# A change to a kernel

A Trainium2 kernel in Tile for eight cores. Each change is traced through the code before it is run; then its result is given, and at the end why.

## The reference

~~~python
import numpy as np
import jax
import jax.numpy as jnp
def _softmax(x, axis=-1):
    return jax.nn.softmax(x, axis=axis)
def _gelu(x):
    return jax.nn.gelu(x, approximate=True)
def _silu(x):
    return jax.nn.silu(x)
def _sigmoid(x):
    return jax.nn.sigmoid(x)
def _layernorm(x, axis=-1, eps=1e-05):
    m = jnp.mean(x, axis=axis, keepdims=True)
    v = jnp.var(x, axis=axis, keepdims=True)
    return (x - m) / jnp.sqrt(v + eps)
def _scatter_add(tgt, idx, src, axis=0):
    return tgt.at[idx].add(src)
def _segment_sum(src, seg, n):
    return jax.ops.segment_sum(src, seg, n)
kernel_name = 'mk_prb_d1_jaxref_r8_962966'
def setup_float32(seed: int=0):
    np.random.seed(seed)
    _w = jnp.asarray
    def _L0_attn_setup():
        import jax, jax.numpy as jnp
        import numpy as np
        import math
        D_MODEL, N_HEADS, D_K, D_C, D_HR = (128, 8, 128, 32, 32)
        B, S = (4, 256)
        key = jax.random.key(0)
        ks = jax.random.split(key, 17)
        def lin(k, fan_in, fan_out):
            lim = 1.0 / math.sqrt(fan_in)
            kw, kb = jax.random.split(k)
            W = jax.random.uniform(kw, (fan_in, fan_out), jnp.float32, -lim, lim)
            b = jax.random.uniform(kb, (fan_out,), jnp.float32, -lim, lim)
            return (W, b)
        W_DQ, b_DQ = lin(ks[0], D_MODEL, D_C)
        W_UQ, b_UQ = lin(ks[1], D_C, N_HEADS * D_K)
        W_DKV, b_DKV = lin(ks[2], D_MODEL, D_C)
        W_UK, b_UK = lin(ks[3], D_C, N_HEADS * D_K)
        W_UV, b_UV = lin(ks[4], D_C, N_HEADS * D_K)
        W_QR, b_QR = lin(ks[5], D_C, N_HEADS * D_HR)
        W_KR, b_KR = lin(ks[6], D_MODEL, D_HR)
        W_O, b_O = lin(ks[7], N_HEADS * D_K, D_MODEL)
        h_t = jax.random.normal(ks[8], (B, S, D_MODEL), jnp.float32)
        return {'h_t': h_t, 'W_DQ': W_DQ, 'b_DQ': b_DQ, 'W_UQ': W_UQ, 'b_UQ': b_UQ, 'W_DKV': W_DKV, 'b_DKV': b_DKV, 'W_UK': W_UK, 'b_UK': b_UK, 'W_UV': W_UV, 'b_UV': b_UV, 'W_QR': W_QR, 'b_QR': b_QR, 'W_KR': W_KR, 'b_KR': b_KR, 'W_O': W_O, 'b_O': b_O}
    _L0_attn_in = _L0_attn_setup()
    def _L0_ffn_setup():
        import jax, jax.numpy as jnp
        import numpy as np
        B, S, D, E, F, TOP_K = (4, 256, 128, 8, 512, 2)
        key = jax.random.key(0)
        k0, k1, k2, k3 = jax.random.split(key, 4)
        init = lambda k, shape, fan: (jax.random.normal(k, shape, jnp.float32) / np.sqrt(fan)).astype(jnp.float32)
        return {'x': jax.random.normal(k0, (B, S, D), jnp.float32), 'gate_w': init(k1, (D, E), D), 'w1': init(k2, (E, D, F), D), 'b1': jnp.zeros((E, F), jnp.float32), 'w2': init(k3, (E, F, D), F), 'b2': jnp.zeros((E, D), jnp.float32)}
    _L0_ffn_in = _L0_ffn_setup()
    _d = {'L0_attn_h_t': _L0_attn_in['h_t'], 'L0_attn_W_DQ': _L0_attn_in['W_DQ'], 'L0_attn_b_DQ': _L0_attn_in['b_DQ'], 'L0_attn_W_UQ': _L0_attn_in['W_UQ'], 'L0_attn_b_UQ': _L0_attn_in['b_UQ'], 'L0_attn_W_DKV': _L0_attn_in['W_DKV'], 'L0_attn_b_DKV': _L0_attn_in['b_DKV'], 'L0_attn_W_UK': _L0_attn_in['W_UK'], 'L0_attn_b_UK': _L0_attn_in['b_UK'], 'L0_attn_W_UV': _L0_attn_in['W_UV'], 'L0_attn_b_UV': _L0_attn_in['b_UV'], 'L0_attn_W_QR': _L0_attn_in['W_QR'], 'L0_attn_b_QR': _L0_attn_in['b_QR'], 'L0_attn_W_KR': _L0_attn_in['W_KR'], 'L0_attn_b_KR': _L0_attn_in['b_KR'], 'L0_attn_W_O': _L0_attn_in['W_O'], 'L0_attn_b_O': _L0_attn_in['b_O'], 'L0_ffn_gate_w': _L0_ffn_in['gate_w'], 'L0_ffn_w1': _L0_ffn_in['w1'], 'L0_ffn_b1': _L0_ffn_in['b1'], 'L0_ffn_w2': _L0_ffn_in['w2'], 'L0_ffn_b2': _L0_ffn_in['b2']}
    _x0 = _d['L0_attn_h_t']
    _d['L0_attn_h_t'] = jax.random.normal(jax.random.fold_in(jax.random.key(0), 1), (4, 1024, 128), dtype=_x0.dtype)
    del _x0
    return _d
def reference_float32(L0_attn_h_t, L0_attn_W_DQ, L0_attn_b_DQ, L0_attn_W_UQ, L0_attn_b_UQ, L0_attn_W_DKV, L0_attn_b_DKV, L0_attn_W_UK, L0_attn_b_UK, L0_attn_W_UV, L0_attn_b_UV, L0_attn_W_QR, L0_attn_b_QR, L0_attn_W_KR, L0_attn_b_KR, L0_attn_W_O, L0_attn_b_O, L0_ffn_gate_w, L0_ffn_w1, L0_ffn_b1, L0_ffn_w2, L0_ffn_b2):
    def _L0_attn_ref(h_t, W_DQ, b_DQ, W_UQ, b_UQ, W_DKV, b_DKV, W_UK, b_UK, W_UV, b_UV, W_QR, b_QR, W_KR, b_KR, W_O, b_O):
        import jax, jax.numpy as jnp
        import numpy as np
        import math
        D_MODEL, N_HEADS, D_K, D_C, D_HR = (128, 8, 128, 32, 32)
        B, S = (4, 256)
        b, s, _ = h_t.shape
        c_q = h_t @ W_DQ + b_DQ
        c_kv = h_t @ W_DKV + b_DKV
        q_c = (c_q @ W_UQ + b_UQ).reshape(b, s, N_HEADS, D_K).transpose(0, 2, 1, 3)
        k_c = (c_kv @ W_UK + b_UK).reshape(b, s, N_HEADS, D_K).transpose(0, 2, 1, 3)
        v_c = (c_kv @ W_UV + b_UV).reshape(b, s, N_HEADS, D_K).transpose(0, 2, 1, 3)
        q_r = (c_q @ W_QR + b_QR).reshape(b, s, N_HEADS, D_HR).transpose(0, 2, 1, 3)
        k_r = (h_t @ W_KR + b_KR)[:, None, :, :]
        k_r = jnp.broadcast_to(k_r, (b, N_HEADS, s, D_HR))
        q = jnp.concatenate([q_c, q_r], axis=-1)
        k = jnp.concatenate([k_c, k_r], axis=-1)
        scale = 1.0 / math.sqrt(D_K + D_HR)
        scores = jnp.einsum('bhsd,bhtd->bhst', q, k) * scale
        attn = jax.nn.softmax(scores, axis=-1)
        o = jnp.einsum('bhst,bhtd->bhsd', attn, v_c)
        o = o.transpose(0, 2, 1, 3).reshape(b, s, N_HEADS * D_K)
        return o @ W_O + b_O
    def _L0_ffn_ref(x, gate_w, w1, b1, w2, b2):
        import jax, jax.numpy as jnp
        import numpy as np
        B, S, D, E, F, TOP_K = (4, 256, 128, 8, 512, 2)
        b, s, d = x.shape
        e = gate_w.shape[1]
        xf = x.reshape(-1, d)
        t = xf.shape[0]
        logits = xf @ gate_w
        top_w, top_idx = jax.lax.top_k(logits, TOP_K)
        top_w = jax.nn.softmax(top_w.astype(jnp.float32), axis=-1).astype(x.dtype)
        combine = jnp.zeros((t, e), x.dtype).at[jnp.arange(t)[:, None], top_idx].add(top_w)
        h = jax.nn.gelu(jnp.einsum('td,edf->tef', xf, w1) + b1, approximate=False)
        y = jnp.einsum('tef,efd->ted', h, w2) + b2
        out = jnp.einsum('ted,te->td', y, combine)
        return out.reshape(b, s, d)
    x = L0_attn_h_t
    xn = _layernorm(x, axis=-1)
    x = x + _L0_attn_ref(xn, L0_attn_W_DQ, L0_attn_b_DQ, L0_attn_W_UQ, L0_attn_b_UQ, L0_attn_W_DKV, L0_attn_b_DKV, L0_attn_W_UK, L0_attn_b_UK, L0_attn_W_UV, L0_attn_b_UV, L0_attn_W_QR, L0_attn_b_QR, L0_attn_W_KR, L0_attn_b_KR, L0_attn_W_O, L0_attn_b_O) + _L0_ffn_ref(xn, L0_ffn_gate_w, L0_ffn_w1, L0_ffn_b1, L0_ffn_w2, L0_ffn_b2)
    return x
_drawn_inputs = setup_float32
def setup_float32(seed=0):
    import zlib
    import numpy as np
    out = dict(_drawn_inputs(seed))
    spreads = {'L0_ffn_b1': (0.0, 0.8), 'L0_ffn_b2': (0.0, 0.72)}
    factors = {'L0_attn_W_DQ': 8.0,
     'L0_attn_b_DQ': 8.0,
     'L0_attn_W_UQ': 8.0,
     'L0_attn_b_UQ': 8.0,
     'L0_attn_W_DKV': 8.0,
     'L0_attn_b_DKV': 4.722,
     'L0_attn_W_UK': 8.0,
     'L0_attn_b_UK': 64.0,
     'L0_attn_W_UV': 3.744,
     'L0_attn_W_QR': 8.0,
     'L0_attn_b_QR': 8.0,
     'L0_attn_W_KR': 8.0,
     'L0_attn_b_KR': 64.0,
     'L0_attn_b_O': 19.569,
     'L0_attn_b_UV': 6.191}
    for name, (base, spread) in spreads.items():
        noise = np.random.default_rng([zlib.crc32(name.encode()), seed]).standard_normal(out[name].shape)
        drawn = base * np.exp(spread * noise) if base else spread * noise
        out[name] = jnp.asarray(drawn.astype(out[name].dtype))
    for name, factor in factors.items():
        out[name] = (out[name] * factor).astype(out[name].dtype)
    return out
def setup_inputs():
    return {k: jnp.asarray(v).astype(jnp.bfloat16) for k, v in setup_float32(0).items()}
def reference(**inputs):
    out = reference_float32(**{k: v.astype(jnp.float32) for k, v in inputs.items()})
    return jax.tree.map(lambda v: v.astype(jnp.bfloat16), out)
~~~

## The kernel

This version passes the check below.

~~~python
import concourse.bass as bass
import concourse.tile as tile
from concourse import mybir
from concourse.masks import make_identity
F32 = mybir.dt.float32
BF = mybir.dt.bfloat16
FP16 = mybir.dt.float16
AF = mybir.ActivationFunctionType
ALU = mybir.AluOpType
AX = mybir.AxisListType
EN = mybir.EngineType
NH = 8
MSC = 64.0
BIG = 3.0e38
N1 = 12
S1_SLOTS = (3, 4, 5, 6, 7, 8, 9, 11, 13, 15)
def input_shard_spec():
    return {"L0_attn_h_t": (("core_a", "core_b"), None, None)}
def kernel(tc, ins, outs):
    nc = tc.nc
    with (
        tc.sbuf_pool(name="cst", bufs=1) as cst,
        tc.sbuf_pool(name="wrk", bufs=1) as wrk,
        tc.psum_pool(name="ps", bufs=1) as ps,
        tc.manual_schedule(engines={EN.PE, EN.Activation, EN.DVE, EN.Pool, EN.SP}),
    ):
        body(tc, nc, ins, outs[0], cst, wrk, ps)
def body(tc, nc, ins, out, cst, wrk, ps):
    x = ins["L0_attn_h_t"]
    W = {k[8:]: v for k, v in ins.items() if k.startswith("L0_attn_") and k != "L0_attn_h_t"}
    G = {k[7:]: v for k, v in ins.items() if k.startswith("L0_ffn_")}
    def row(v):
        return v[:].rearrange("(o n) -> o n", o=1)
    def big():
        return ps.tile([128, 2, 512], F32, name="big", tag="big", bufs=2)
    def sp(dt=F32):
        return ps.tile([128, 2, 512 if dt == F32 else 1024], dt, name="sp", tag="sp", bufs=2)
    nc.scalar.preload_act_table(AF.Sqrt)
    xa = cst.tile([128, 8, 128], BF, name="xa")
    uqk = cst.tile([65, 1024], BF, name="uqk")
    wk = cst.tile([128, 64], BF, name="wk")
    wqr = cst.tile([33, 256], BF, name="wqr")
    wdq = cst.tile([128, 128], BF, name="wdq")
    cqbb = cst.tile([128, 1], BF, name="cqbb")
    gw = cst.tile([128, 8], BF, name="gw")
    w1 = cst.tile([128, 8, 512], BF, name="w1")
    w2 = cst.tile([128, 8, 4, 128], BF, name="w2")
    b1r = cst.tile([8, 512], BF, name="b1r")
    b2c = cst.tile([33, 128], FP16, name="b2c")
    b2r = cst.tile([8, 128], BF, name="b2r")
    uv = cst.tile([32, 1024], BF, name="uv")
    wo = cst.tile([128, 8, 128], BF, name="wo")
    buvr = cst.tile([8, 128], BF, name="buvr")
    bdkv = cst.tile([128, 1], BF, name="bdkv")
    bo = cst.tile([1, 128], BF, name="bo")
    idb = cst.tile([128, 128], BF, name="idb")
    idh = cst.tile([128, 128], FP16, name="idh")
    idm = cst.tile([128, 128], BF, name="idm")
    nc.gpsimd.dma_start(out=wqr[0:32, :], in_=W["W_QR"][:, :])
    nc.gpsimd.dma_start(out=uqk[32:33, :], in_=row(W["b_UQ"]))
    make_identity(nc, idb[:])
    nc.gpsimd.memset(cqbb[:], 0.0)
    nc.gpsimd.memset(wdq[:], 0.0)
    nc.scalar.dma_start(out=uqk[0:32, :], in_=W["W_UQ"][:, :])
    nc.scalar.dma_start(out=uqk[33:65, :], in_=W["W_UK"][:, :])
    pid = nc.sync.partition_id()
    half = pid % 2
    xf = x[0]
    nc.sync.dma_start(out=xa[:, 0:4, :], in_=xf[bass.ds(half * 512, 512), :].rearrange("(p t) d -> p t d", p=128))
    nc.sync.dma_start(out=xa[:, 4:8, :], in_=xf[bass.ds((1 - half) * 512, 512), :].rearrange("(p t) d -> p t d", p=128))
    nc.sync.dma_start(out=wk[:, 0:32], in_=W["W_DKV"][:, :])
    nc.sync.dma_start(out=wk[:, 32:64], in_=W["W_KR"][:, :])
    nc.gpsimd.dma_start(out=wqr[32:33, :], in_=row(W["b_QR"]))
    nc.gpsimd.dma_start(out=b1r[:], in_=G["b1"][:, :])
    nc.gpsimd.dma_start(out=wdq[:, 0:32], in_=W["W_DQ"][:, :])
    for r in (0, 64):
        nc.gpsimd.dma_start(out=cqbb[r : r + 32, :], in_=W["b_DQ"][:].rearrange("(n o) -> n o", o=1))
    nc.gpsimd.dma_start(out=gw[:], in_=G["gate_w"][:, :])
    for e in (slice(0, 2), slice(2, 5), slice(5, 8)):
        nc.sync.dma_start(out=w1[:, e, :], in_=G["w1"][e].rearrange("e d f -> d e f"))
        nc.sync.dma_start(out=w2[:, e, :, :], in_=G["w2"][e].rearrange("e (p c) d -> p e c d", p=128))
    nc.sync.dma_start(out=uv[:], in_=W["W_UV"][:, :])
    nc.sync.dma_start(out=wo[:], in_=W["W_O"][:, :].rearrange("(h p) d -> p h d", p=128))
    nc.sync.dma_start(out=buvr[:], in_=W["b_UV"][:].rearrange("(h p) -> h p", p=128))
    nc.sync.dma_start(out=b2r[:], in_=G["b2"][:, :])
    nc.sync.dma_start(out=bo[:], in_=row(W["b_O"]))
    for r in range(4):
        nc.sync.dma_start(out=bdkv[32 * r : 32 * r + 32, :], in_=W["b_DKV"][:].rearrange("(n o) -> n o", o=1))
    gts = cst.tile([64, 8, 64], FP16, name="gts")
    nc.vector.memset(gts[:], 0.0)
    combh = cst.tile([128, 4, 33], FP16, name="combh")
    nc.vector.memset(combh[:], 0.0)
    nc.vector.memset(combh[:, :, 32:33], 1.0)
    nc.vector.memset(b2c[:], 0.0)
    nc.vector.tensor_copy(idh[:], idb[:])
    nc.vector.tensor_scalar(idm[:], idb[:], -1.0 / MSC, None, op0=ALU.mult)
    kb = cst.tile([128, 1], F32, name="kb")
    nc.vector.tensor_tensor(kb[:], idb[:, 33:34], idb[:, 97:98], op=ALU.add)
    nc.vector.tensor_scalar(kb[:], kb[:], MSC, None, op0=ALU.mult)
    cqb = cst.tile([128, 1], F32, name="cqb")
    nc.vector.tensor_tensor(cqb[:], idb[:, 32:33], idb[:, 96:97], op=ALU.add)
    mt = cst.tile([128, 16, 128], BF, name="mt")
    nc.vector.memset(mt[:, 0:4, :].rearrange("p a b -> p (a b)"), 0.0)
    cv = cst.tile([128, 8, 33], BF, name="cv")
    eps = cst.tile([128, 1], F32, name="eps")
    nc.vector.memset(eps[:], 1e-5)
    def warm(dst, n):
        for _ in range(n):
            nc.tensor.matmul(dst, lhsT=idb[:], rhs=idb[:], start=True, stop=True, skip_group_check=True)
    xn = cst.tile([128, 8, 128], FP16, name="xn")
    xnT = cst.tile([128, 1024], FP16, name="xnT")
    uqkT = cst.tile([128, 8, 66], BF, name="uqkT")
    wkT = cst.tile([64, 128], BF, name="wkT")
    hk = cst.tile([128, 512], FP16, name="hk")
    b1T = cst.tile([128, 4, 8], F32, name="b1T")
    st6 = cst.tile([128, 8, 6], F32, name="st6")
    mv = cst.tile([128, 8, 2], F32, name="mv")
    rs = cst.tile([128, 8], F32, name="rs")
    nb = cst.tile([128, 8], F32, name="nb")
    def stats(t):
        nc.vector.bn_stats(out=st6[:, t, :], in_=xa[:, t, :])
    def aggr(t):
        nc.vector.bn_aggr(out=mv[:, t, :], in_=st6[:, t, :])
    def std(g):
        q = slice(4 * g, 4 * g + 4)
        nc.scalar.activation(rs[:, q], mv[:, q, 1], AF.Sqrt, bias=eps[:, 0:1])
    def rstd(g):
        q = slice(4 * g, 4 * g + 4)
        nc.vector.reciprocal(rs[:, q], rs[:, q])
    def norm(t):
        nc.vector.tensor_scalar(xn[:, t, :], xa[:, t, :], mv[:, t, 0:1], rs[:, t : t + 1], op0=ALU.subtract, op1=ALU.mult)
    wm = sp()
    warm(wm[:, 0, 0:128], 12)
    pt = sp(BF)
    for h in range(NH):
        nc.tensor.transpose(pt[:, 0, 66 * h : 66 * h + 65], uqk[0:65, h * 128 : (h + 1) * 128], idb[0:65, 0:65])
    warm(wm[:, 0, 0:128], 6)
    ptv = pt[:, 0, 0:528].rearrange("p (h c) -> p h c", h=8)
    nc.scalar.copy(uqkT[:, :, 0:65], ptv[:, :, 0:65])
    for t in range(4):
        stats(t)
    for t in range(4):
        aggr(t)
    std(0)
    gt = big()
    gtv = gt[0:64, 0, 0:272].rearrange("p (h c) -> p h c", h=8)
    for h in range(NH):
        nc.tensor.matmul(gtv[0:32, h, 0:33], lhsT=uqkT[:, h, 33:65], rhs=uqkT[:, h, 0:33], start=True, stop=True, skip_group_check=True)
    for h in range(NH):
        nc.tensor.matmul(gtv[32:64, h, 0:33], lhsT=wqr[0:33, 32 * h : 32 * h + 32], rhs=idb[0:33, 0:33], start=True, stop=True, skip_group_check=True)
    nc.tensor.transpose(pt[0:64, 1, 0:128], wk[:], idb[:])
    nc.scalar.copy(gts[:, :, 0:33], gtv[:, :, 0:33])
    nc.scalar.copy(wkT[:], pt[0:64, 1, 0:128])
    for t in (4, 5):
        stats(t)
    rstd(0)
    stats(6)
    for t in range(4):
        norm(t)
    stats(7)
    for t in range(4, 8):
        aggr(t)
    px = sp(FP16)
    for t in range(2):
        nc.tensor.transpose(px[:, 0, t * 128 : (t + 1) * 128], xn[:, t, :], idh[:])
    nc.tensor.matmul(gt[:, 1, :], lhsT=wkT[:], rhs=gts[:].rearrange("p h c -> p (h c)"), start=True, stop=True)
    for t in range(2, 4):
        nc.tensor.transpose(px[:, 0, t * 128 : (t + 1) * 128], xn[:, t, :], idh[:])
    for c in range(4):
        nc.tensor.transpose(pt[:, 1, 256 + 8 * c : 264 + 8 * c], b1r[:, c:512:4], idb[0:8, 0:8])
    nc.vector.tensor_copy(xnT[:, 0:512], px[:, 0, 0:512])
    std(1)
    nc.scalar.preload_act_table(AF.Gelu)
    nc.scalar.copy(b1T[:].rearrange("p c e -> p (c e)"), pt[:, 1, 256:288])
    nc.scalar.mul(hk[:], gt[:, 1, :], 1.0 / float(160.0) ** 0.5)
    rstd(1)
    norm(4)
    norm(5)
    nc.gpsimd.tensor_copy(wdq[:, 64:96], wdq[:, 0:32])
    nc.gpsimd.tensor_tensor(cqb[:], cqb[:], cqbb[:], op=ALU.add)
    q = slice(6, 8)
    nc.gpsimd.tensor_tensor(nb[:, q], mv[:, q, 0], rs[:, q], op=ALU.mult)
    nc.gpsimd.tensor_scalar(nb[:, q], nb[:, q], -1.0, None, op0=ALU.mult)
    for t in (6, 7):
        nc.gpsimd.tensor_scalar(xn[:, t, :], xa[:, t, :], rs[:, t : t + 1], nb[:, t : t + 1], op0=ALU.mult, op1=ALU.add)
    cq = cst.tile([128, 512], FP16, name="cq")
    kp = cst.tile([128, 4, 1024], FP16, name="kp")
    units = [(st, p) for st in range(4) for p in range(4)]
    pms, qms, pts, ss, us, fin, hts = {}, {}, {}, {}, {}, {}, {}
    def keys_mm(p):
        pk = big()
        for g in range(2):
            nc.tensor.matmul(pk[:, g, :], lhsT=hk[:, p * 128 : (p + 1) * 128], rhs=xnT[:, g * 512 : (g + 1) * 512], start=True, stop=True)
        return pk
    def keys(p):
        pk = keys_mm(p)
        nc.scalar.activation(kp[:, p, :].rearrange("p (g t) -> p g t", g=2), pk[:], AF.Identity, bias=kb[:, 0:1])
    def s1_step(k):
        st, p = units[k // 2]
        g, u = k % 2, k // 2
        s = sp()
        for a in range(2):
            r = slice(64 * a, 64 * a + 64)
            nc.tensor.matmul(s[:, a, :], lhsT=cq[r, st * 128 : (st + 1) * 128], rhs=kp[r, p, g * 512 : (g + 1) * 512], start=True, stop=True)
        if k % 4 == 0:
            pms[u // 2] = wrk.tile([128, 2, 2, 2], F32, name="pm", tag="pm", bufs=4)
        pm = pms[u // 2]
        nc.vector.tensor_reduce(out=pm[:, u % 2, g, :], in_=s[:], axis=AX.X, op=ALU.max)
        if k % 4 == 3:
            nc.vector.tensor_tensor(mt[:, u - 1 : u + 1, 33:128:64], pm[:, :, 0, :], pm[:, :, 1, :], op=ALU.max)
    def caq(i, m):
        pq = m[:, 1, 0:256].rearrange("p (b s) -> p b s", b=2)
        for b in range(2):
            nc.tensor.matmul(pq[:, b, :], lhsT=mt[:, 2 * i + b, :], rhs=idm[:], start=True, stop=True, skip_group_check=True)
        st = i // 2
        qm = wrk.tile([128, 2, 128], FP16, name="qm", tag="qm", bufs=4)
        nc.vector.tensor_tensor(qm[:], pq, cq[:, st * 128 : (st + 1) * 128].unsqueeze(1).to_broadcast([128, 2, 128]), op=ALU.add)
        qms[2 * i], qms[2 * i + 1] = qm[:, 0, :], qm[:, 1, :]
    def up(h):
        e = h // 2
        ph = big()
        for b in range(2):
            c = 2 * (h % 2) + b
            nc.tensor.matmul(ph[:, b, :], lhsT=w1[:, e, c:512:4], rhs=xnT[:, 0:512], start=True, stop=True)
        for b in range(2):
            c = 2 * (h % 2) + b
            ht = wrk.tile([128, 512], BF, name="ht", tag="ht", bufs=14)
            nc.scalar.activation(ht[:], ph[:, b, :], AF.Gelu, bias=b1T[:, c, e : e + 1])
            hts[e, c] = ht
    lg = cst.tile([128, 4, 8], F32, name="lg")
    top = cst.tile([128, 4, 8], F32, name="top")
    sel = cst.tile([128, 4, 8], F32, name="sel")
    mid = cst.tile([128, 4], F32, name="mid")
    comb = cst.tile([128, 4, 8], F32, name="comb")
    combT = cst.tile([33, 512], FP16, name="combT")
    acc = cst.tile([128, 4, 128], F32, name="acc")
    pys = {}
    def down(h):
        e, q = h // 2, 2 * (h % 2)
        py = sp()
        for t in (0, 1):
            for c in range(4):
                nc.tensor.matmul(py[:, 0, 128 * t : 128 * t + 128], lhsT=hts[e, c][:, (q + t) * 128 : (q + t + 1) * 128], rhs=w2[:, e, c, :], start=(c == 0), stop=(c == 3), skip_group_check=True)
        yw = wrk.tile([128, 2, 128], F32, name="yw", tag="yw", bufs=3)
        nc.vector.tensor_tensor(yw[:], py[:, 0, 0:256].rearrange("p (t d) -> p t d", t=2), comb[:, q : q + 2, e].unsqueeze(2).to_broadcast([128, 2, 128]), op=ALU.mult)
        nc.gpsimd.tensor_tensor(acc[:, q : q + 2, :], acc[:, q : q + 2, :], yw[:], op=ALU.add)
    def gate_mm():
        pg = sp()[:, 0, 0:32].rearrange("p (t e) -> p t e", t=4)
        for t in range(4):
            nc.tensor.matmul(pg[:, t, :], lhsT=xnT[:, t * 128 : (t + 1) * 128], rhs=gw[:], start=True, stop=True, skip_group_check=True)
        nc.vector.tensor_copy(lg[:], pg)
    def router_a():
        for t in range(4):
            nc.vector.max(out=top[:, t, :], in_=lg[:, t, :])
        nc.vector.tensor_tensor(mid[:], top[:, :, 0], top[:, :, 1], op=ALU.add)
        nc.vector.memset(top[:, :, 2:8], BIG)
        nc.vector.tensor_scalar(mid[:], mid[:], 0.5, None, op0=ALU.mult)
        for t in range(4):
            nc.vector.match_replace(out=sel[:, t, :], in_to_replace=top[:, t, :], in_values=lg[:, t, :], imm_value=-BIG)
        nc.vector.tensor_tensor(comb[:], lg[:], mid[:].unsqueeze(2).to_broadcast([128, 4, 8]), op=ALU.subtract)
    def router_b():
        nc.scalar.activation(comb[:], comb[:], AF.Tanh)
        nc.gpsimd.tensor_scalar(sel[:], sel[:], -BIG, None, op0=ALU.is_equal)
        nc.gpsimd.tensor_scalar(comb[:], comb[:], 0.5, 0.5, op0=ALU.mult, op1=ALU.add)
        nc.gpsimd.tensor_tensor(comb[:], comb[:], sel[:], op=ALU.mult)
        nc.gpsimd.tensor_copy(combh[:, :, 0:8], comb[:])
    def router_T():
        pcT = sp(FP16)[0:33, 0, 0:512]
        for t in range(4):
            nc.tensor.transpose(pcT[:, t * 128 : (t + 1) * 128], combh[:, t, :], idh[:])
        nc.scalar.copy(combT[:], pcT)
    def values():
        pv = sp()[:, 0, 0:256].rearrange("p (t c) -> p t c", t=8)
        for t in range(8):
            nc.tensor.matmul(pv[:, t, :], lhsT=xnT[:, t * 128 : (t + 1) * 128], rhs=wk[:, 0:32], start=True, stop=True, skip_group_check=True)
        nc.scalar.copy(cv[:, :, 0:32], pv)
    u0 = big()
    q0 = sp()
    def gelu(ph, b, h):
        e, c = h // 2, 2 * (h % 2) + b
        ht = wrk.tile([128, 512], BF, name="ht", tag="ht", bufs=14)
        nc.scalar.activation(ht[:], ph[:, b, :], AF.Gelu, bias=b1T[:, c, e : e + 1])
        hts[e, c] = ht
    nc.tensor.matmul(u0[:, 0, :], lhsT=w1[:, 0, 0:512:4], rhs=xnT[:, 0:512], start=True, stop=True)
    gelu(u0, 0, 0)
    nc.tensor.matmul(q0[:, 0, :], lhsT=wdq[:], rhs=xnT[:, 0:512], start=True, stop=True)
    nc.tensor.matmul(q0[:, 1, :], lhsT=hk[:, 0:128], rhs=xnT[:, 0:512], start=True, stop=True)
    nc.vector.tensor_scalar(cq[:, 0:128], q0[:, 0, 0:128], cqb[:, 0:1], None, op0=ALU.add)
    nc.vector.tensor_scalar(kp[:, 0, 0:512], q0[:, 1, :], kb[:, 0:1], None, op0=ALU.add)
    nc.tensor.matmul(u0[:, 1, :], lhsT=w1[:, 0, 1:512:4], rhs=xnT[:, 0:512], start=True, stop=True)
    gelu(u0, 1, 0)
    px = sp(FP16)
    for t in range(4):
        nc.tensor.transpose(px[:, 0, t * 128 : (t + 1) * 128], xn[:, 4 + t, :], idh[:])
    nc.vector.tensor_copy(xnT[:, 512:1024], px[:, 0, 0:512])
    nc.vector.tensor_scalar(cq[:, 128:512], q0[:, 0, 128:512], cqb[:, 0:1], None, op0=ALU.add)
    k0 = big()
    nc.tensor.matmul(k0[:, 0, :], lhsT=hk[:, 0:128], rhs=xnT[:, 512:1024], start=True, stop=True)
    nc.scalar.activation(kp[:, 0, 512:1024], k0[:, 0, :], AF.Identity, bias=kb[:, 0:1])
    up(1)
    s1_step(0)
    nc.gpsimd.memset(cv[:], 1.0)
    nc.gpsimd.memset(mt[:, 4:16, :].rearrange("p a b -> p (a b)"), 0.0)
    nc.gpsimd.tensor_copy(acc[:], xa[:, 0:4, :])
    gate_mm()
    s1_step(1)
    keys(1)
    router_a()
    k = 2
    extra = {2: [router_b], 3: [lambda: keys(2)], 5: [lambda: keys(3)], 10: [router_T], 12: [values]}
    for h in range(2, 19):
        if h < 16:
            up(h)
        if h >= 3:
            down(h - 3)
        for f in extra.get(h, []):
            f()
        if k < N1 and h in S1_SLOTS:
            s1_step(k)
            k += 1
    uvT = cst.tile([128, 8, 32], BF, name="uvT")
    buvT = cst.tile([128, 8], BF, name="buvT")
    wvo = cst.tile([128, 2, 128], FP16, name="wvo")
    def outw1():
        pu = sp(BF)[:, 0, 0:288].rearrange("p (h c) -> p h c", h=9)
        for h in range(NH):
            nc.tensor.transpose(pu[:, h, :], uv[:, h * 128 : (h + 1) * 128], idb[0:32, 0:32])
        nc.tensor.transpose(pu[:, 8, 0:8], buvr[:], idb[0:8, 0:8])
        nc.vector.tensor_copy(uvT[:], pu[:, 0:8, :])
        nc.vector.tensor_copy(buvT[:], pu[:, 8, 0:8])
    def outw2():
        pvo = sp()[:, 0, 0:256].rearrange("p (j d) -> p j d", j=2)
        for h in range(NH):
            q = 32 * (h % 4)
            nc.tensor.matmul(pvo[q : q + 32, h // 4, :], lhsT=uvT[:, h, :], rhs=wo[:, h, :], start=True, stop=True, tile_position=(0, q), skip_group_check=True)
        nc.vector.tensor_copy(wvo[:], pvo)
    def outw3():
        pc = sp()[0:1, 0, 0:128]
        for h in range(NH):
            nc.tensor.matmul(pc, lhsT=buvT[:, h : h + 1], rhs=wo[:, h, :], start=(h == 0), stop=False)
        for j in range(2):
            nc.tensor.matmul(pc, lhsT=bdkv[:], rhs=wvo[:, j, :], start=False, stop=False)
        nc.tensor.matmul(pc, lhsT=idb[0:1, 0:1], rhs=bo[:], start=False, stop=True)
        nc.vector.tensor_copy(b2c[0:8, :], b2r[:])
        nc.vector.tensor_copy(b2c[32:33, :], pc)
    def s2_fill(j):
        u, g = j // 2, j % 2
        p = units[u][1]
        s = big()
        for t in range(4):
            for a in range(2):
                r = slice(64 * a, 64 * a + 64)
                k0 = (4 * g + t) * 128
                nc.tensor.matmul(s[:, a, t * 128 : (t + 1) * 128], lhsT=kp[r, p, k0 : k0 + 128], rhs=qms[u][r, :], start=True, stop=True, skip_group_check=True)
        ss[j] = s
    def expo(j):
        u, g = j // 2, j % 2
        if g == 0:
            pts[u] = wrk.tile([128, 2, 1024], BF, name="pT", tag="pT", bufs=4)
        nc.scalar.activation(pts[u][:, :, 512 * g : 512 * g + 512], ss[j][:], AF.Exp)
    un = {st: cst.tile([128, 8, 32], FP16, name=f"un{st}") for st in range(4)}
    def pv(u, m):
        st, p = units[u]
        po = m[:, 0, 0:66].rearrange("p (a c) -> p a c", a=2)
        for a in range(2):
            for t in range(8):
                nc.tensor.matmul(po[:, a, :], lhsT=pts[u][:, a, t * 128 : (t + 1) * 128], rhs=cv[:, t, :], start=(t == 0), stop=(t == 7), skip_group_check=True)
        ri = wrk.tile([128, 2], F32, name="ri", tag="ri", bufs=4)
        nc.vector.reciprocal(ri[:], po[:, :, 32])
        nc.vector.tensor_tensor(un[st][:, 2 * p : 2 * p + 2, :], po[:, :, 0:32], ri[:].unsqueeze(2).to_broadcast([128, 2, 32]), op=ALU.mult)
    ob = [cst.tile([128, 128], BF, name=f"ob{st}") for st in range(4)]
    every = [cst.tile([128, 8, 128], BF, name=f"ev{st}") for st in range(4)]
    of = out[:, :, :].rearrange("b s d -> (b s) d").rearrange("(r p t) d -> p r t d", r=8, p=128)
    def fin2(st):
        pT = sp(FP16)[:, 0, 0:256].rearrange("p (j s) -> p j s", j=2)
        for j in range(2):
            nc.tensor.transpose(pT[:, j, :], un[st][:, 4 * j : 4 * j + 4, :].rearrange("p h c -> p (h c)"), idh[:])
        uT = wrk.tile([128, 2, 128], FP16, name="uT", tag="uT", bufs=2)
        nc.vector.tensor_copy(uT[:], pT)
        fin[st] = uT
    def fin3(st, cc):
        uT = fin[st]
        pf = sp()[:, 0, 0:128]
        for j in range(2):
            nc.tensor.matmul(pf, lhsT=uT[:, j, :], rhs=wvo[:, j, :], start=(j == 0), stop=False)
        nc.tensor.matmul(pf, lhsT=combT[:, st * 128 : (st + 1) * 128], rhs=b2c[:], start=False, stop=True)
        nc.vector.tensor_tensor(ob[st][:], pf, acc[:, st, :], op=ALU.add)
        cc.remote_dma_broadcast_einops(every[st][:], ob[st][:], remote_sem=cc.sems[st], repeat="R p d -> S p R d")
    def store(st, cc):
        cc.wait_inc(cc.sems[st], 16, acquire=[every[st][:]])
        nc.sync.dma_start(out=of[:, :, st, :], in_=every[st][:])
    with tc.collective(replica_groups=[list(range(8))], shared_outs=[e[:] for e in every], sems=4) as cc:
        caq(0, sp())
        s2_fill(0)
        todo = {1: [outw1], 3: [outw2], 5: [outw3]}
        for st in range(3):
            todo.setdefault(8 * st + 11, []).append(lambda st=st: fin2(st))
            todo.setdefault(8 * st + 13, []).append(lambda st=st: fin3(st, cc))
        for j in range(32):
            u, g = j // 2, j % 2
            expo(j)
            if j + 1 < 32:
                s2_fill(j + 1)
            if k < 32 and j % 4 != 3:
                s1_step(k)
                k += 1
            if g == 0:
                m = sp() if u >= 1 else None
                if u >= 1:
                    pv(u - 1, m)
                if u % 2 == 1 and u < 15:
                    caq((u + 1) // 2, m)
            for f in todo.get(j, []):
                f()
        pv(15, sp())
        fin2(3)
        for st in range(3):
            store(st, cc)
        fin3(3, cc)
        store(3, cc)
~~~

## The check

Each version is built for the chip and then run in the instruction-level simulator with its race detector on. The run must end, and the outputs must be finite and agree with the reference within bounds. A version can fail by a data race, a semaphore race, a deadlock, NaN or inf, wrong values, a read of memory that it has not written, or a refusal by the build. The simulator fills memory that was never written with NaN and refuses most reads of bytes that still belong to an earlier tile. Tile gives a tile its slot at its first write; tiles of one tag take their slots in the order in which the code first writes them, while other ready work may be reordered; a deadlock over slots is found when the kernel is built.

## Change 1, to the kernel above

~~~diff
--- before.py
+++ after.py
@@ -12,8 +12,6 @@
 NH = 8
 MSC = 64.0
 BIG = 3.0e38
-N1 = 12
-S1_SLOTS = (3, 4, 5, 6, 7, 8, 9, 11, 13, 15)
 def input_shard_spec():
     return {"L0_attn_h_t": (("core_a", "core_b"), None, None)}
 def kernel(tc, ins, outs):
@@ -224,7 +222,7 @@
             nc.tensor.matmul(ph[:, b, :], lhsT=w1[:, e, c:512:4], rhs=xnT[:, 0:512], start=True, stop=True)
         for b in range(2):
             c = 2 * (h % 2) + b
-            ht = wrk.tile([128, 512], BF, name="ht", tag="ht", bufs=14)
+            ht = wrk.tile([128, 512], BF, name="ht", tag="ht", bufs=18)
             nc.scalar.activation(ht[:], ph[:, b, :], AF.Gelu, bias=b1T[:, c, e : e + 1])
             hts[e, c] = ht
     lg = cst.tile([128, 4, 8], F32, name="lg")
@@ -235,17 +233,16 @@
     combT = cst.tile([33, 512], FP16, name="combT")
     acc = cst.tile([128, 4, 128], F32, name="acc")
     pys = {}
-    def down(h):
-        e, q = h // 2, 2 * (h % 2)
-        py = sp()
-        for t in (0, 1):
+    def down(e, m):
+        for t in range(4):
             for c in range(4):
-                nc.tensor.matmul(py[:, 0, 128 * t : 128 * t + 128], lhsT=hts[e, c][:, (q + t) * 128 : (q + t + 1) * 128], rhs=w2[:, e, c, :], start=(c == 0), stop=(c == 3), skip_group_check=True)
-        yw = wrk.tile([128, 2, 128], F32, name="yw", tag="yw", bufs=3)
-        nc.vector.tensor_tensor(yw[:], py[:, 0, 0:256].rearrange("p (t d) -> p t d", t=2), comb[:, q : q + 2, e].unsqueeze(2).to_broadcast([128, 2, 128]), op=ALU.mult)
-        nc.gpsimd.tensor_tensor(acc[:, q : q + 2, :], acc[:, q : q + 2, :], yw[:], op=ALU.add)
-    def gate_mm():
-        pg = sp()[:, 0, 0:32].rearrange("p (t e) -> p t e", t=4)
+                nc.tensor.matmul(m[:, 0, 128 * t : 128 * t + 128], lhsT=hts[e, c][:, t * 128 : (t + 1) * 128], rhs=w2[:, e, c, :], start=(c == 0), stop=(c == 3), skip_group_check=True)
+    def down_comb(e, m):
+        yw = wrk.tile([128, 4, 128], F32, name="yw", tag="yw", bufs=3)
+        nc.vector.tensor_tensor(yw[:], m[:, 0, :].rearrange("p (t d) -> p t d", t=4), comb[:, :, e].unsqueeze(2).to_broadcast([128, 4, 128]), op=ALU.mult)
+        nc.gpsimd.tensor_tensor(acc[:], acc[:], yw[:], op=ALU.add)
+    def gate_mm(m):
+        pg = m[:, 0, 0:32].rearrange("p (t e) -> p t e", t=4)
         for t in range(4):
             nc.tensor.matmul(pg[:, t, :], lhsT=xnT[:, t * 128 : (t + 1) * 128], rhs=gw[:], start=True, stop=True, skip_group_check=True)
         nc.vector.tensor_copy(lg[:], pg)
@@ -264,13 +261,13 @@
         nc.gpsimd.tensor_scalar(comb[:], comb[:], 0.5, 0.5, op0=ALU.mult, op1=ALU.add)
         nc.gpsimd.tensor_tensor(comb[:], comb[:], sel[:], op=ALU.mult)
         nc.gpsimd.tensor_copy(combh[:, :, 0:8], comb[:])
-    def router_T():
-        pcT = sp(FP16)[0:33, 0, 0:512]
+    def router_T(m):
+        pcT = m[0:33, 1, :].bitcast(FP16)[:, 0:512]
         for t in range(4):
             nc.tensor.transpose(pcT[:, t * 128 : (t + 1) * 128], combh[:, t, :], idh[:])
         nc.scalar.copy(combT[:], pcT)
-    def values():
-        pv = sp()[:, 0, 0:256].rearrange("p (t c) -> p t c", t=8)
+    def values(m):
+        pv = m[:, 1, 0:256].rearrange("p (t c) -> p t c", t=8)
         for t in range(8):
             nc.tensor.matmul(pv[:, t, :], lhsT=xnT[:, t * 128 : (t + 1) * 128], rhs=wk[:, 0:32], start=True, stop=True, skip_group_check=True)
         nc.scalar.copy(cv[:, :, 0:32], pv)
@@ -278,7 +275,7 @@
     q0 = sp()
     def gelu(ph, b, h):
         e, c = h // 2, 2 * (h % 2) + b
-        ht = wrk.tile([128, 512], BF, name="ht", tag="ht", bufs=14)
+        ht = wrk.tile([128, 512], BF, name="ht", tag="ht", bufs=18)
         nc.scalar.activation(ht[:], ph[:, b, :], AF.Gelu, bias=b1T[:, c, e : e + 1])
         hts[e, c] = ht
     nc.tensor.matmul(u0[:, 0, :], lhsT=w1[:, 0, 0:512:4], rhs=xnT[:, 0:512], start=True, stop=True)
@@ -299,50 +296,55 @@
     nc.scalar.activation(kp[:, 0, 512:1024], k0[:, 0, :], AF.Identity, bias=kb[:, 0:1])
     up(1)
     s1_step(0)
-    nc.gpsimd.memset(cv[:], 1.0)
-    nc.gpsimd.memset(mt[:, 4:16, :].rearrange("p a b -> p (a b)"), 0.0)
-    nc.gpsimd.tensor_copy(acc[:], xa[:, 0:4, :])
-    gate_mm()
-    s1_step(1)
-    keys(1)
-    router_a()
-    k = 2
-    extra = {2: [router_b], 3: [lambda: keys(2)], 5: [lambda: keys(3)], 10: [router_T], 12: [values]}
-    for h in range(2, 19):
-        if h < 16:
-            up(h)
-        if h >= 3:
-            down(h - 3)
-        for f in extra.get(h, []):
-            f()
-        if k < N1 and h in S1_SLOTS:
-            s1_step(k)
-            k += 1
     uvT = cst.tile([128, 8, 32], BF, name="uvT")
     buvT = cst.tile([128, 8], BF, name="buvT")
     wvo = cst.tile([128, 2, 128], FP16, name="wvo")
-    def outw1():
-        pu = sp(BF)[:, 0, 0:288].rearrange("p (h c) -> p h c", h=9)
+    def outw1(m):
+        pu = m[:, 1, :].bitcast(BF)[:, 0:288].rearrange("p (h c) -> p h c", h=9)
         for h in range(NH):
             nc.tensor.transpose(pu[:, h, :], uv[:, h * 128 : (h + 1) * 128], idb[0:32, 0:32])
         nc.tensor.transpose(pu[:, 8, 0:8], buvr[:], idb[0:8, 0:8])
-        nc.vector.tensor_copy(uvT[:], pu[:, 0:8, :])
-        nc.vector.tensor_copy(buvT[:], pu[:, 8, 0:8])
-    def outw2():
-        pvo = sp()[:, 0, 0:256].rearrange("p (j d) -> p j d", j=2)
+        nc.scalar.copy(uvT[:], pu[:, 0:8, :])
+        nc.scalar.copy(buvT[:], pu[:, 8, 0:8])
+    def outw2(m):
+        pvo = m[:, 1, 0:256].rearrange("p (j d) -> p j d", j=2)
         for h in range(NH):
             q = 32 * (h % 4)
             nc.tensor.matmul(pvo[q : q + 32, h // 4, :], lhsT=uvT[:, h, :], rhs=wo[:, h, :], start=True, stop=True, tile_position=(0, q), skip_group_check=True)
-        nc.vector.tensor_copy(wvo[:], pvo)
-    def outw3():
-        pc = sp()[0:1, 0, 0:128]
+        nc.scalar.copy(wvo[:], pvo)
+    def outw3(m):
+        pc = m[0:1, 1, 0:128]
         for h in range(NH):
             nc.tensor.matmul(pc, lhsT=buvT[:, h : h + 1], rhs=wo[:, h, :], start=(h == 0), stop=False)
         for j in range(2):
             nc.tensor.matmul(pc, lhsT=bdkv[:], rhs=wvo[:, j, :], start=False, stop=False)
         nc.tensor.matmul(pc, lhsT=idb[0:1, 0:1], rhs=bo[:], start=False, stop=True)
-        nc.vector.tensor_copy(b2c[0:8, :], b2r[:])
-        nc.vector.tensor_copy(b2c[32:33, :], pc)
+        nc.gpsimd.tensor_copy(b2c[0:8, :], b2r[:])
+        nc.scalar.copy(b2c[32:33, :], pc)
+    nc.gpsimd.memset(cv[:], 1.0)
+    nc.gpsimd.memset(mt[:, 4:16, :].rearrange("p a b -> p (a b)"), 0.0)
+    nc.gpsimd.tensor_copy(acc[:], xa[:, 0:4, :])
+    m = sp()
+    gate_mm(m)
+    s1_step(1)
+    keys(1)
+    router_a()
+    extra = {2: router_T, 3: values, 4: outw1, 5: outw2, 6: outw3}
+    for e in range(1, 8):
+        if e == 1:
+            router_b()
+        else:
+            m = sp()
+            down(e - 2, m)
+            if e - 2 in extra:
+                extra[e - 2](m)
+            down_comb(e - 2, m)
+        s1_step(2 * e)
+        up(2 * e)
+        if e < 3:
+            keys(e + 1)
+        s1_step(2 * e + 1)
+        up(2 * e + 1)
     def s2_fill(j):
         u, g = j // 2, j % 2
         p = units[u][1]
@@ -371,16 +373,16 @@
     ob = [cst.tile([128, 128], BF, name=f"ob{st}") for st in range(4)]
     every = [cst.tile([128, 8, 128], BF, name=f"ev{st}") for st in range(4)]
     of = out[:, :, :].rearrange("b s d -> (b s) d").rearrange("(r p t) d -> p r t d", r=8, p=128)
-    def fin2(st):
-        pT = sp(FP16)[:, 0, 0:256].rearrange("p (j s) -> p j s", j=2)
+    def fin2(st, m):
+        pT = m[:, 1, 256:512].bitcast(FP16)[:, 0:256].rearrange("p (j s) -> p j s", j=2)
         for j in range(2):
             nc.tensor.transpose(pT[:, j, :], un[st][:, 4 * j : 4 * j + 4, :].rearrange("p h c -> p (h c)"), idh[:])
         uT = wrk.tile([128, 2, 128], FP16, name="uT", tag="uT", bufs=2)
         nc.vector.tensor_copy(uT[:], pT)
         fin[st] = uT
-    def fin3(st, cc):
+    def fin3(st, cc, m):
         uT = fin[st]
-        pf = sp()[:, 0, 0:128]
+        pf = m[:, 1, 256:384]
         for j in range(2):
             nc.tensor.matmul(pf, lhsT=uT[:, j, :], rhs=wvo[:, j, :], start=(j == 0), stop=False)
         nc.tensor.matmul(pf, lhsT=combT[:, st * 128 : (st + 1) * 128], rhs=b2c[:], start=False, stop=True)
@@ -390,31 +392,44 @@
         cc.wait_inc(cc.sems[st], 16, acquire=[every[st][:]])
         nc.sync.dma_start(out=of[:, :, st, :], in_=every[st][:])
     with tc.collective(replica_groups=[list(range(8))], shared_outs=[e[:] for e in every], sems=4) as cc:
-        caq(0, sp())
+        nc.scalar.preload_act_table(AF.Exp)
+        m = sp()
+        down(6, m)
+        outw3(m)
+        down_comb(6, m)
+        k = 16
+        m = sp()
+        caq(0, m)
         s2_fill(0)
-        todo = {1: [outw1], 3: [outw2], 5: [outw3]}
-        for st in range(3):
-            todo.setdefault(8 * st + 11, []).append(lambda st=st: fin2(st))
-            todo.setdefault(8 * st + 13, []).append(lambda st=st: fin3(st, cc))
+        s1_step(k)
+        s2_fill(1)
+        m = sp()
+        down(7, m)
+        down_comb(7, m)
+        s1_step(k + 1)
+        k += 2
         for j in range(32):
             u, g = j // 2, j % 2
             expo(j)
-            if j + 1 < 32:
+            if g == 1:
+                m = sp()
+                if u >= 1:
+                    pv(u - 1, m)
+                if u % 2 == 0 and u < 14:
+                    caq(u // 2 + 1, m)
+                if u % 4 == 2 and u > 2:
+                    fin2(u // 4 - 1, m)
+                if u % 4 == 3 and u > 3:
+                    fin3(u // 4 - 1, cc, m)
+            if j >= 1 and j + 1 < 32:
                 s2_fill(j + 1)
-            if k < 32 and j % 4 != 3:
+            if (g == 0 or u in (3, 7)) and k < 32:
                 s1_step(k)
                 k += 1
-            if g == 0:
-                m = sp() if u >= 1 else None
-                if u >= 1:
-                    pv(u - 1, m)
-                if u % 2 == 1 and u < 15:
-                    caq((u + 1) // 2, m)
-            for f in todo.get(j, []):
-                f()
-        pv(15, sp())
-        fin2(3)
+        m = sp()
+        pv(15, m)
+        fin2(3, m)
         for st in range(3):
             store(st, cc)
-        fin3(3, cc)
+        fin3(3, cc, sp())
         store(3, cc)
~~~

### Trace

1. The hunks in order.
 - `N1`, `S1_SLOTS` are removed.
 - The `ht` tag goes from 14 to 18 buffers, in `up` and in `gelu`.
 - `down` now takes a whole expert into bank 0 of a passed `m`. `down_comb` weights all four token tiles; `yw` becomes [128,4,128].
 - `gate_mm`, `router_T`, `values` take `m`; the last two use bank 1.
 - `outw1/2/3` move up, take bank 1 of `m`, and evacuate on ScalarE (the `b2r` copy on GpSimd).
 - The `h` loop becomes an `e` loop over 1..7.
 - `fin2`, `fin3` use columns 256 upward of bank 1 of `m`.
 - The attention loop gets a new prologue, a fill two ahead, and new slots for `pv`, `caq`, `fin2`, `fin3`, `s1_step`.

2. Removed names. `N1` and `S1_SLOTS` stood only in the removed `h` loop. `k` is next read in the attention loop, after `k = 16`. `hts`, `pms`, `qms` are dicts made earlier. `extra[6]` is never reached by the loop, since its last `e - 2` is 5; `outw3(m)` is called explicitly after `down(6, m)`. No name is left unbound.

3. Which experts exist when `down` reads them? `gelu(u0,0,0)`, `gelu(u0,1,0)` and `up(1)` make `hts[0,0..3]`. Trip e=1 makes expert 1 by `up(2)`, `up(3)`. Trip e=2 runs `down(0)`, then `up(4)`, `up(5)`. Trip e=4 runs `down(2)` and makes expert 4. Trip e=7 runs `down(5)` and makes expert 7. `down(6)` and `down(7)` follow, so every expert is added once. Two experts, eight tiles, wait when each `down` starts; 18 slots cannot starve.

4. Is the weighting right? `m[:, 0, :]` is 512 fp32, one bank, viewed as 4 by 128. `comb[:, :, e].unsqueeze(2)` broadcasts [128,4,1] to [128,4,128]. `hts[e,c]` is cut at `t * 128` for t=0..3, and `acc[:]` is [128,4,128]. The shapes agree. Each t group opens with `start=(c == 0)`, which clears the bank's bits, but the earlier t groups have already finished. Data is not cleared, so the four sums survive.

5. Is `comb` ready? `router_a` runs before the loop and `router_b` in e=1, while the first `down_comb` is in e=2. The DVE read follows the Pool writes of `comb`, and Tile makes that wait. `combh` is written in e=1 and transposed in e=4 by `router_T`.

6. Bank 1 beside bank 0. In e=4 PE writes bank 0 (`down`), then bank 1 (`router_T`); ScalarE reads bank 1 while VectorE reads bank 0. The Trainium skill's PSUM page makes a collision a matter of two engines in one bank and quadrant; these are two banks. Inside one bank Tile orders the pair of engines.

7. The bitcasts. `m[0:33, 1, :].bitcast(FP16)` gives 1024 halves on a contiguous run, of which 512 are used, four transposes of [128,33]. `outw1` takes 288 bf16 values, nine blocks of 32; the ninth is read only in its written 8 columns. `fin2` takes fp32 columns 256 to 383 as 256 halves. The output dtype equals the input dtype each time. Runs are even and word aligned, so pairwise transpose writes land properly.

8. Operands on the new engines. ScalarE reads PSUM and writes SBUF in `nc.scalar.copy(uvT...)`, `wvo`, `b2c[32:33, :]`: allowed. `nc.gpsimd.tensor_copy(b2c[0:8, :], b2r[:])` is SBUF to SBUF, so no PSUM operand reaches GpSimd. The copy from partition 0 to partition 32 on ScalarE starts on quadrant boundaries; the Trainium skill states no ban on that for ScalarE, so a small doubt remains. `b2c` was zeroed in full earlier.

9. Output weight order. `outw1` is in e=6 (`e - 2` = 4), `outw2` in e=7, `outw3` after `down(6)`. `uvT`, `buvT`, `wvo` are each written before the next step reads them. `pc` is one group, start at h=0 and stop at `bo`, alone in its bank.

10. `s1_step` against keys. `keys(1)` precedes k=2; `keys(2)` is in e=1, before k=4 in e=2; `keys(3)` is in e=2, before k=6 in e=3. By the end of e=7, k=15 is done.

11. Count k after that: 16 and 17 in the prologue. Then j=0:18, 2:19, 4:20, 6:21, 7:22, 8:23, 10:24, 12:25, 14:26, 15:27, 16:28, 18:29, 20:30, 22:31. `caq(i)` needs k=4i+3. `caq(4)` at j=13 needs 19; `caq(5)` at j=17 needs 23; `caq(6)` at j=21 needs 27; `caq(7)` at j=25 needs 31. All are met, and `caq(1..3)` need at most 15.

12. Score fills. Fills 0 and 1 come before the loop. At j=0 none is made; at j=1 fill 2 reads `qms[1]` from `caq(0)`; at j=3 fill 4 reads `qms[2]` from `caq(1)` at j=1. A middle one: fill 16 at j=15 needs `caq(4)`, made at j=13. The last is fill 31 at j=30, from `caq(7)`. `big` has two slots: fill 2 needs slot 0, released by `expo(0)`, which is earlier on ScalarE. No cycle.

13. Can `sp` deadlock under the fixed queue order? Each `m` is written and read before the next `sp()` tile is written: in trip e, `down`, extra and `down_comb` all precede `s1_step(2 * e)`. In the loop `pv`, `caq`, `fin2`, `fin3` precede the trip's `s1_step`. The prologue reads each `m` before two more tiles open. Code order is therefore a legal serial order, so no ring of waits exists.

14. `pv` and finishing. `pv(u-1)` runs at odd j for u=1..15, `pv(15)` after. `fin2(0)` at u=6 needs units 0..3, finished at u=4. `fin2(2)` at u=14 needs unit 11, finished at u=12. `fin3` follows at u=7, 11, 15. At u=6 `caq(4)` and `fin2(0)` share bank 1: might a transpose strike while VectorE reads `pq`? Bank tracking makes PE wait, and the columns (0 to 255, 256 to 383) are disjoint with completed groups.

15. `fin3(0)` needs `acc`, `combT`, `b2c`, `wvo`; all are produced before j=0. `fin3(3, cc, sp())` writes its own columns before reading them. Semaphore calls and `store` are unchanged, one broadcast per `st`.

16. Activation table: `preload_act_table(AF.Exp)` follows the last Gelu (`up(15)`); afterwards only copies and Exp run, and copy sits in every set.

17. Space: `ht` adds 4 KiB and `yw` 3 KiB per partition, small beside tiles that sum to far below 208 KiB.

18. Weighing. No step found a missing write, a stale slot or a cycle. The riskiest access is the shared bank 1 of `m` at u=6, closed by `pT = m[:, 1, 256:512]...` lying beyond `pq` and by Tile's bank ordering. The remaining doubt is a builder refusal of a bitcast view or of the partition shift. A pass is expected.

Verdict before the run: it passes the check (chance of passing: 84 in 100).

### Result

The version passed the check.

## Why change 1 passed

A near version produced NaN or inf:

~~~text
concourse.bass_interp.WorkerFailure: Worker process crashed during simulation: 1 (exit code 1), 2 (exit code 1), 3 (exit code 1), 4 (exit code 1), 5 (exit code 1), 6 (exit code 1), 7 (exit code 1), 8 (exit code 1)
Worker 1 raised bass_rust.NonfiniteError: dt.float32@big_1436_set:[[1024, 128], [1, 1024]]_acted has 53572 nonfinite elements, 40.8721923828125%
(The other workers' errors are in this exception's `raised`, and on stderr.)
~~~

From that version to this one:

~~~diff
--- before.py
+++ after.py
@@ -424,5 +424,5 @@
             if j >= 1 and j + 1 < 32:
                 s2_fill(j + 1)
-            if g == 0 and k < 32:
+            if (g == 0 or u in (3, 7)) and k < 32:
                 s1_step(k)
                 k += 1
~~~

The weakest point is the pace of `s1_step` against `caq`. `caq(7, m)` runs at j=25 and subtracts the row maxima in `mt[:, 14:16, ...]`, which `s1_step(31)` writes. Nothing forces that order: Tile can only follow dependencies in the order the code issues them, and an `mt` slice not yet filled is not unwritten memory, because `nc.gpsimd.memset(mt[:, 4:16, :]...` has zeroed it.

With `if (g == 0 or u in (3, 7)) and k < 32:` the loop issues 18 at j=0, 22 at j=7, 27 at j=15 and 31 at j=22, three trips before `caq(7)`.

The near version had only `g == 0`, one step per even j: 18 at j=0, 27 at j=18, 30 at j=24, 31 at j=26. `caq(7)` at j=25 then read the memset zeros for units 14 and 15, so `qm` lacked the maximum and `expo` took raw scores. The earlier `caq` calls were still in time (`caq(6)` at j=21 needs 27, issued at j=18).

The message fits: an `_acted` check on a tile of tag `big`, the tag that `expo` reads, with 53572 nonfinite elements, 40.87%. The message names no unit; the `if` line is the only difference and puts only `caq(7)` out of order, so the tile belongs to unit 14 or 15.

The rule comes from the code: `caq(i)` must be issued after step 4i+3.

The trace in hindsight. The forecast was right. Step 11 decided it: it listed every `s1_step` of the loop and set `caq(7)` at j=25 against 31 at j=22; the near version fails exactly that comparison.

Two steps are loose, and neither touches the verdict. Step 1's "a fill two ahead" fits only the prologue, which makes fills 0 and 1: in the loop `s2_fill(j + 1)` still runs one ahead. Step 3's eight waiting tiles hold for `down(0)` to `down(6)`; `down(7)` starts with only expert 7's four. Steps 11, 12, 14 and 17 were recounted and hold.

The pass settles the doubts of steps 8 and 18 for the build and simulator: the ScalarE copy into partition 32 and the bitcast views are accepted; no run on a chip is shown. Step 8 rested on a missing ban rather than a stated rule. Step 11 did not say what a late step would do: zeros from the memset, hence overflow.

To carry over. When a software-pipelined loop's producer slots are thinned or moved, list the trip of every producer step and every consumer, through the last, especially where the buffer was memset: a late producer then gives plausible stale zeros, not an unwritten read.
